# Reordering the start-up of the dense phase (first transforms, high/low splits and first products) half by half

A Trainium2 kernel in raw Bass, reviewed for correctness before it was run.

## The reference

~~~python
import numpy as np
import jax
import jax.numpy as jnp
def _softmax(x, axis=-1):
    return jax.nn.softmax(x, axis=axis)
def _gelu(x):
    return jax.nn.gelu(x, approximate=True)
def _silu(x):
    return jax.nn.silu(x)
def _sigmoid(x):
    return jax.nn.sigmoid(x)
def _layernorm(x, axis=-1, eps=1e-5):
    m = jnp.mean(x, axis=axis, keepdims=True)
    v = jnp.var(x, axis=axis, keepdims=True)
    return (x - m) / jnp.sqrt(v + eps)
def _scatter_add(tgt, idx, src, axis=0):
    return tgt.at[idx].add(src)
def _segment_sum(src, seg, n):
    return jax.ops.segment_sum(src, seg, n)
kernel_name = 'mk_conv_preact_d1_conv_nchw256_d2cb5a'
def setup_inputs(seed: int = 0):
    np.random.seed(seed)
    _w = jnp.asarray
    def _rec_inputs():
        import jax
        import jax.numpy as jnp
        _gk = jax.random.key(seed)
        x = -0.0003957 + 1 * jax.random.normal(jax.random.fold_in(_gk, 1), (16, 256, 56, 56), jnp.float32)
        return x
    x = _rec_inputs()
    def _L0_conv_setup():
        import jax, jax.numpy as jnp
        import numpy as np
        DIM, K, B, H, W = (256, 7, 16, 56, 56)
        EPS = 1e-05
        def _conv(x, w, pad, groups=1):
            return jax.lax.conv_general_dilated(x, w, window_strides=(1, 1), padding=[(pad, pad), (pad, pad)], dimension_numbers=('NCHW', 'OIHW', 'NCHW'), feature_group_count=groups)
        def _bn(x, g, b, m, v):
            scale = g / jnp.sqrt(v + EPS)
            bias = b - m * scale
            return x * scale[None, :, None, None] + bias[None, :, None, None]
        def _silu(x):
            return x * jax.nn.sigmoid(x)
        key = jax.random.key(seed)
        ks = jax.random.split(key, 12)
        f = lambda k_, shp, s=0.05: jax.random.normal(k_, shp, jnp.float32) * s
        d = {'x': jax.random.normal(ks[0], (B, DIM, H, W), jnp.float32), 'w3': f(ks[1], (DIM, DIM, 3, 3)), 'g1': 1.0 + f(ks[2], (DIM,)), 'b1': f(ks[3], (DIM,)), 'm1': f(ks[4], (DIM,)), 'v1': jax.random.uniform(ks[4], (DIM,), jnp.float32) + 0.5, 'w1': f(ks[5], (DIM, DIM, 1, 1)), 'g2': 1.0 + f(ks[6], (DIM,)), 'b2': f(ks[7], (DIM,)), 'm2': f(ks[8], (DIM,)), 'v2': jax.random.uniform(ks[8], (DIM,), jnp.float32) + 0.5, 'dw7': f(ks[9], (DIM, 1, 7, 7)), 'dwk': f(ks[10], (DIM, 1, K, K)), 'g3': 1.0 + f(ks[11], (DIM,)), 'b3': f(ks[11], (DIM,)), 'm3': f(ks[11], (DIM,)), 'v3': jax.random.uniform(ks[11], (DIM,), jnp.float32) + 0.5}
        return d
    _L0_conv_all = _L0_conv_setup()
    _L0_conv_in = {k: v for k, v in _L0_conv_all.items() if k in ('w3', 'g1', 'b1', 'm1', 'v1', 'w1', 'g2', 'b2', 'm2', 'v2', 'dw7', 'dwk', 'g3', 'b3', 'm3', 'v3', )}
    del _L0_conv_all
    return {
        "x": x,
        "L0_conv_w3": _L0_conv_in["w3"],
        "L0_conv_g1": _L0_conv_in["g1"],
        "L0_conv_b1": _L0_conv_in["b1"],
        "L0_conv_m1": _L0_conv_in["m1"],
        "L0_conv_v1": _L0_conv_in["v1"],
        "L0_conv_w1": _L0_conv_in["w1"],
        "L0_conv_g2": _L0_conv_in["g2"],
        "L0_conv_b2": _L0_conv_in["b2"],
        "L0_conv_m2": _L0_conv_in["m2"],
        "L0_conv_v2": _L0_conv_in["v2"],
        "L0_conv_dw7": _L0_conv_in["dw7"],
        "L0_conv_dwk": _L0_conv_in["dwk"],
        "L0_conv_g3": _L0_conv_in["g3"],
        "L0_conv_b3": _L0_conv_in["b3"],
        "L0_conv_m3": _L0_conv_in["m3"],
        "L0_conv_v3": _L0_conv_in["v3"],
    }
def reference(x, L0_conv_w3, L0_conv_g1, L0_conv_b1, L0_conv_m1, L0_conv_v1, L0_conv_w1, L0_conv_g2, L0_conv_b2, L0_conv_m2, L0_conv_v2, L0_conv_dw7, L0_conv_dwk, L0_conv_g3, L0_conv_b3, L0_conv_m3, L0_conv_v3):
    import jax
    import jax.numpy as jnp
    def _L0_conv_ref(x, w3, g1, b1, m1, v1, w1, g2, b2, m2, v2, dw7, dwk, g3, b3, m3, v3):
        import jax, jax.numpy as jnp
        import numpy as np
        DIM, K, B, H, W = (256, 7, 16, 56, 56)
        EPS = 1e-05
        def _conv(x, w, pad, groups=1):
            return jax.lax.conv_general_dilated(x, w, window_strides=(1, 1), padding=[(pad, pad), (pad, pad)], dimension_numbers=('NCHW', 'OIHW', 'NCHW'), feature_group_count=groups)
        def _bn(x, g, b, m, v):
            scale = g / jnp.sqrt(v + EPS)
            bias = b - m * scale
            return x * scale[None, :, None, None] + bias[None, :, None, None]
        def _silu(x):
            return x * jax.nn.sigmoid(x)
        rep = _silu(_bn(_conv(x, w3, 1), g1, b1, m1, v1) + _bn(_conv(x, w1, 0), g2, b2, m2, v2))
        y = rep + _conv(x, dw7, 3, groups=DIM) + _conv(x, dwk, K // 2, groups=DIM)
        return _silu(_bn(y, g3, b3, m3, v3))
    def _gn(v, G=32, eps=1e-5):
        B_, C_, H_, W_ = v.shape
        g = v.reshape(B_, G, C_ // G, H_, W_)
        m = jnp.mean(g, axis=(2, 3, 4), keepdims=True)
        s = jnp.var(g, axis=(2, 3, 4), keepdims=True)
        return ((g - m) / jnp.sqrt(s + eps)).reshape(v.shape)
    def _ln_c(v, eps=1e-6):
        m = jnp.mean(v, axis=1, keepdims=True)
        s = jnp.var(v, axis=1, keepdims=True)
        return (v - m) / jnp.sqrt(s + eps)
    def _ln_t(v, eps=1e-5):
        m = jnp.mean(v, axis=-1, keepdims=True)
        s = jnp.var(v, axis=-1, keepdims=True)
        return (v - m) / jnp.sqrt(s + eps)
    def _to_tokens(v):
        B_, C_, H_, W_ = v.shape
        return v.reshape(B_, C_, H_ * W_).transpose(0, 2, 1)
    def _from_tokens(t, like):
        B_, C_, H_, W_ = like.shape
        return t.transpose(0, 2, 1).reshape(B_, C_, H_, W_)
    x = x + _L0_conv_ref(_gn(x), L0_conv_w3, L0_conv_g1, L0_conv_b1, L0_conv_m1, L0_conv_v1, L0_conv_w1, L0_conv_g2, L0_conv_b2, L0_conv_m2, L0_conv_v2, L0_conv_dw7, L0_conv_dwk, L0_conv_g3, L0_conv_b3, L0_conv_m3, L0_conv_v3)
    return x
_drawn_inputs = setup_inputs
def setup_inputs(seed=0):
    import zlib
    import numpy as np
    out = dict(_drawn_inputs(seed))
    spreads = {}
    factors = {'L0_conv_b1': 3.752,
     'L0_conv_m1': 3.216,
     'L0_conv_g2': 3.666,
     'L0_conv_b2': 3.26,
     'L0_conv_m2': 3.269,
     'L0_conv_b3': 3.17,
     'L0_conv_m3': 3.018}
    for name, (base, spread) in spreads.items():
        noise = np.random.default_rng([zlib.crc32(name.encode()), seed]).standard_normal(out[name].shape)
        drawn = base * np.exp(spread * noise) if base else spread * noise
        out[name] = jnp.asarray(drawn.astype(out[name].dtype))
    for name, factor in factors.items():
        out[name] = (out[name] * factor).astype(out[name].dtype)
    return out
~~~

## The kernel before

This version passed the check below.

Parts that the change does not touch are left out, as marked.

~~~python
from contextlib import ExitStack
import numpy as np
import concourse.bass as bass
from concourse import mybir
F32 = mybir.dt.float32
F16 = mybir.dt.float16
ALU = mybir.AluOpType
ACT = mybir.ActivationFunctionType
AXX = mybir.AxisListType.X
P = 128
B, C, H, W = 16, 256, 56, 56
HW = H * W
CT = C // P
GROUP_C = C // 32
GN_EPS = 1e-5
BN_EPS = 1e-5
XS = 32.0
WS = 256.0
K7 = 7
R7 = K7 // 2
PITCH = W + R7
REACH = R7 * PITCH + R7
OUT_BLOCKS = -(-(PITCH * (H - 1) + W) // P)
TAP_BLOCKS = 4
LEAD = REACH - P
IN_BLOCKS = OUT_BLOCKS + 1
STRIP = TAP_BLOCKS * P
VEC = STRIP + P
CC = 16
CHUNKS = C // CC
BH = B // 2
SG = 4
SGROUPS = CC // SG
IN_BATCHES = -(-IN_BLOCKS // 4)
HALF_BLOCKS = OUT_BLOCKS // 2
KW = 6
WPAD = W + 2
STEP_ROWS = H // 2
X_ROWS = STEP_ROWS + 1
QUADS = STEP_ROWS // 4
N3 = QUADS * W
NT = STEP_ROWS * W
def strip_centre():
    return P + LEAD + P - 1
def build(nc, x, w3, g1, b1, m1, v1, w1, g2, b2, m2, v2, dw7, dwk, g3, b3, m3, v3, ident_d, gmat_d, out):
    root = ExitStack()
    def sb(ctx, name, shape, dt=F32):
        return ctx.enter_context(nc.sbuf_tensor(name, shape, dt))
    def sem(name):
        return root.enter_context(nc.semaphore(name))
    x3 = x.rearrange("b c h w -> b c (h w)")
    out3 = out.rearrange("b c h w -> b c (h w)")
    vec_d = nc.dram_tensor("strip_vectors", [C, 2, VEC], F16, kind="Internal").ap()
    dw_d = nc.dram_tensor("depthwise_out", [B, C, OUT_BLOCKS * P], F32, kind="Internal").ap()
    st_d = nc.dram_tensor("gn_stats", [B, C, 2], F32, kind="Internal").ap()
    with root:
        bank = [root.enter_context(nc.psum_tensor(f"bank{i}", [P, 512], F32)) for i in range(8)]
# ... lines 58 to 75 left out
def view(region, at, shape, dt=F32):
    n = int(np.prod(shape)) // (1 if dt == F32 else 2)
    flat = region[:, at:at + n]
    if dt != F32:
# ... lines 80 to 84 left out
def half_image(x3, st_d, b, h):
    r = 0 if h == 0 else STEP_ROWS - 1
    rows = x3[bass.ds(b, 1), :, r * W:(r + X_ROWS) * W].rearrange("a (k p) q -> p k (a q)", p=P)
    return rows, st_d[bass.ds(b, 1)].rearrange("a (k p) v -> p k (a v)", p=P)
def wait(eng, sem, value):
    if not isinstance(value, int) or value > 0:
        eng.wait_ge(sem, value)
def depthwise(nc, sb, sem, bank, mem, weights, ident_d, dw7, dwk, x3, vec_d, dw_d, st_d, gmat_d):
    T, CV, BK, GS = bank[0:2], bank[2:6], bank[6], bank[7]
    w3, w1, bn1, bn2, bn3 = weights
    ident, dw_scale = mem.ident, mem.dw_scale
    with ExitStack() as ctx:
# ... lines 97 to 99 left out
        D = [view(mem.low, 2 * IN_BLOCKS * P, [2, CC, IN_BLOCKS * B], F16)[0],
             view(mem.mid, 0, [2, CC, IN_BLOCKS * B], F16)[0]]
        S = [view(mem.mid, CC * IN_BLOCKS * B + g * SG * STRIP, [SG, 2, STRIP], F16)[0] for g in range(SGROUPS)]
# ... lines 103 to 110 left out
        Y = [sb(ctx, f"Y{s}", [P, 2, OUT_BLOCKS, CC * BH]) for s in range(2)]
        O = [sb(ctx, f"O{q}", [P, HALF_BLOCKS * P]) for q in range(2)]
# ... lines 113 to 167 left out
        def has(n, last):
            return not isinstance(n, int) or n <= last
        def in_blocks(k):
            return range(4 * k, min(4 * k + 4, IN_BLOCKS))
        IN_SLOTS = [(h, k) for h in range(2) for k in range(IN_BATCHES)]
        OUT_SLOTS = [(h, q, range(4 * k, min(4 * k + 4, HALF_BLOCKS))) for h in range(2) for q in range(2)
                     for k in range(4)]
        BATCHES = [(co, ci, k) for co in range(CT) for k in range(KW) for ci in range(CT)]
        BN_STEPS = 12
        WEIGHT_STEPS = [33, 50]
        FILTER_STEPS = 11
        block = ctx.enter_context(nc.Block())
        @block.gpsimd
        def _(pool):
            def load_x(n, h):
                wait(pool, xp_ready[h], n)
                src = x3[h * BH:(h + 1) * BH, bass.ds(n * CC, CC), :].rearrange("b c q -> c b q")
                pool.dma_start(Xa[h][:], src).then_inc(xa_loaded[h], 16)
# ... lines 186 to 207 left out
        def _(sp):
# ... lines 209 to 240 left out
            def step(n, m, s):
                for g in range(SGROUPS):
                    if has(n, CHUNKS - 2):
                        sp.wait_ge(cv_full[SG - 1], n * SGROUPS + g + 1)
                        load_strips(n + 1, g)
                    if not (isinstance(n, int) and n == 0):
                        store_out(n - 1, g)
                if has(n, CHUNKS - 3):
# ... lines 249 to 256 left out
        @block.tensor
        def _(pe):
            def group_mean(n, h):
                wait(pe, q_var[1 - h], n + h)
                pe.wait_ge(q_aggr[h], n + 1)
                nc.tensor.matmul(GS[:, 2 * h:2 * h + 1], gmat[:], mv[h][:, 0:1], start=True, stop=True
                                 ).then_inc(q_gmean[h], 1)
            def group_var(n, h):
                pe.wait_ge(q_dev[h], n + 1)
                nc.tensor.matmul(GS[:, 2 * h + 1:2 * h + 2], gmat[:], dev[h][:, 1:2], start=True, stop=True
                                 ).then_inc(q_gvar[h], 1)
            def transpose_in(n, slot):
                h, k = IN_SLOTS[slot]
                if k == 0:
                    pe.wait_ge(xp_ready[h], n + 1)
                wait(pe, t_low[slot % 2], n * 7 + slot // 2)
                for j, b in enumerate(in_blocks(k)):
                    last = nc.tensor.transpose(T[slot % 2][:, j * P:(j + 1) * P],
                                               Xp[h][:, b * P:(b + 1) * P], ident[:])
                last.then_inc(t_full[slot % 2], 1)
            def transpose_out(n, s, slot):
                h, q, blocks = OUT_SLOTS[slot]
                if slot == 0:
                    for i in range(4):
                        pe.wait_ge(cv_free[i], (n + 1) * 4)
                wait(pe, bk_free, n * 16 + slot)
                for j, b in enumerate(blocks):
                    last = nc.tensor.transpose(BK[:, j * P:(j + 1) * P],
                                               Y[s][:, h, q * HALF_BLOCKS + b, :], ident[:])
                last.then_inc(bk_full, 1)
            def convolve(n, s, c):
                if c == 0:
                    for i in range(2):
                        pe.wait_ge(t_low[i], (n + 1) * 7)
                if c % SG == 0:
                    pe.wait_ge(s_loaded[c // SG], (n + 1) * 16)
                wait(pe, cv_free[c % 4], n * 4 + c // 4)
                strip, data, acc = S[c // SG], D[s], CV[c % 4]
                n_out = OUT_BLOCKS * B
                for z, (hs, hd) in enumerate(((0, 0), (0, 1), (1, 0))):
                    for j in (1, 2, 0, 3):
                        lo = B if j == 0 else 0
                        hi = n_out - B if j == 3 else n_out
                        last = nc.tensor.matmul(
                            acc[:, lo:hi], strip[:, c % SG, hs, j * P:(j + 1) * P],
                            data[:, hd, c, lo + (j - 1) * B:hi + (j - 1) * B],
                            start=(z == 0 and j == 1), stop=(z == 2 and j == 3))
                last.then_inc(cv_full[c % 4], 1)
            pe.wait_ge(s_const, 32)
            group_mean(0, 0)
            group_var(0, 0)
# ... lines 308 to 318 left out
            def step(n, m, s):
                first = isinstance(n, int) and n == 0
                for c in range(CC):
                    convolve(n, s, c)
                    if first and c == 0:
                        group_var(1, 1)
                    if not first:
                        transpose_out(n - 1, 1 - s, c)
                    if c < len(IN_SLOTS) and has(n, CHUNKS - 2):
                        transpose_in(n + 1, c)
                    if has(n, CHUNKS - 3):
# ... lines 330 to 333 left out
            def weights_batch(n):
                co, ci, k = BATCHES[n]
                pe.wait_ge(w_step, WEIGHT_STEPS[co])
                wait(pe, wt_low[n % 2], n // 2)
                for d in range(3):
                    last = nc.tensor.transpose(T[n % 2][:, d * P:(d + 1) * P],
                                               wk[:, co, k, d, ci * P:(ci + 1) * P], ident[:])
                last.then_inc(wt_full[n % 2], 1)
            chunks(pe, step)
            for n in range(len(BATCHES)):
                if n < CC:
# ... lines 345 to 347 left out
        def _(act):
# ... lines 349 to 360 left out
            def take_out(n, slot):
                h, q, blocks = OUT_SLOTS[slot]
                if slot % 4 == 0:
                    wait(act, o_stored[q], (n * 2 + h) * 16)
                act.wait_ge(bk_full, n * 16 + slot + 1)
                dst = O[q][:, blocks[0] * P:(blocks[-1] + 1) * P].rearrange("p (k m) -> p k m", m=P)
# ... lines 367 to 382 left out
            def step(n, m, s):
                first = isinstance(n, int) and n == 0
                for c in range(CC):
                    if c in (9, 13) and has(n, CHUNKS - 3):
                        group_std(n + 2, c // 4 - 2)
                    take_conv(n, s, c)
                    if not first:
                        take_out(n - 1, c)
                    if c < len(IN_SLOTS) and has(n, CHUNKS - 2):
                        take_high(n + 1, 1 - s, c)
            chunks(act, step)
            for n, (co, ci, k) in enumerate(BATCHES):
                if n < CC:
                    take_out(CHUNKS - 1, n)
                act.wait_ge(wt_full[n % 2], n // 2 + 1)
                nc.scalar.copy(wt[:, ci, k, :, 0, co * P:(co + 1) * P],
                               T[n % 2][:, 0:3 * P].rearrange("p (d m) -> p d m", m=P)).then_inc(wt_high[n % 2], 1)
        @block.vector
        def _(dve):
# ... lines 402 to 409 left out
            def stat_deviation(n, m, s, h):
                dve.wait_ge(q_gmean[h], n + 1)
                wait(dve, st_stored[s], m * 32)
                wait(dve, xp_ready[h], n)
                nc.vector.tensor_scalar(neg[h][:], GS[:, 2 * h:2 * h + 1], -1.0, None, ALU.mult)
                nc.vector.tensor_tensor(dev[h][:, 0:1], mv[h][:, 0:1], GS[:, 2 * h:2 * h + 1], ALU.subtract
# ... lines 416 to 423 left out
            def normalise(n, s, h):
# ... lines 425 to 436 left out
                slot = IN_BATCHES * (h + 1) - 1
                if not (isinstance(n, int) and n == 0):
                    dve.wait_ge(t_full[slot % 2], n * 7 - 7 + slot // 2 + 1)
                dst = Xp[h][:, LEAD:LEAD + H * PITCH].rearrange("p (y x) -> p y x", x=PITCH)[:, :, 0:W]
                nc.vector.tensor_scalar(dst, Xa[h][:].rearrange("p (y x) -> p y x", x=W), neg[h][:],
                                        st[s][h][:, 1:2], ALU.add, ALU.mult).then_inc(xp_ready[h], 1)
            def take_low(n, s, slot):
                h, k = IN_SLOTS[slot]
                nb = len(in_blocks(k))
                dve.wait_ge(t_high[slot % 2], n * 7 + slot // 2 + 1)
                def part(z):
                    return D[s][:, z].rearrange("p c (k b) -> p k c b", b=B)[:, 4 * k:4 * k + nb, :, h * BH:(h + 1) * BH]
                src = T[slot % 2][:, 0:nb * P].rearrange("p (k c b) -> p k c b", c=CC, b=BH)
                nc.vector.tensor_tensor(part(1), src, part(0), ALU.subtract).then_inc(t_low[slot % 2], 1)
            def prepare_filters():
                done = 0
                def link(ins, hold=True):
                    nonlocal done
                    ins.then_inc(s_filter, 1)
                    done += 1
                    if hold:
                        dve.wait_ge(s_filter, done)
                link(nc.vector.memset(vec[:], 0.0), False)
                dve.wait_ge(s_dw, 32)
                link(nc.vector.tensor_tensor(dwa[:], dwa[:], dwb[:], ALU.add))
                link(nc.vector.tensor_reduce(dmax[:], dwa[:], AXX, ALU.max), False)
                link(nc.vector.tensor_reduce(dmin[:], dwa[:], AXX, ALU.min))
                link(nc.vector.scalar_tensor_tensor(dmax[:], dmin[:], -1.0, dmax[:], ALU.mult, ALU.max))
# ... lines 465 to 472 left out
                link(nc.vector.tensor_copy(vech[:, :, 0, :], vec[:]))
                link(nc.vector.tensor_tensor(vech[:, :, 1, :], vec[:], vech[:, :, 0, :], ALU.subtract), False)
                assert done == FILTER_STEPS
            done = 0
            v, ts, tt, stt = nc.vector, nc.vector.tensor_scalar, nc.vector.tensor_tensor, \
                nc.vector.scalar_tensor_tensor
            def link(ins, hold=True):
                nonlocal done
                ins.then_inc(w_step, 1)
# ... lines 482 to 484 left out
            def bn_variance():
                dve.wait_ge(bn_loaded, 16 * 12)
                link(ts(pn[:, :, 3, :], pn[:, :, 3, :], BN_EPS, None, ALU.add), False)
            def prepare_bn():
                var = pn[:, :, 3, :]
# ... lines 490 to 497 left out
                link(tt(pn[:, :, 1, :], pn[:, :, 1, :], pn[:, :, 2, :], ALU.subtract))
                link(tt(mem.bias1[:], pn[:, 0, 1, :], pn[:, 1, 1, :], ALU.add), False)
                link(v.tensor_copy(mem.bias3[:], pn[:, 2, 1, :]), False)
                link(v.tensor_copy(mem.fold3[:], fold[:, 2, :]), False)
                assert done == BN_STEPS
            def prepare_weights():
                dve.wait_ge(w_loaded, 32)
                for k in range(CT):
                    link(ts(wn[:, k], wn[:, k], fold[:, 0, k:k + 1], None, ALU.mult))
                    link(stt(wn[:, k, :, 4], wc[:, k], fold[:, 1, k:k + 1], wn[:, k, :, 4], ALU.mult, ALU.add),
                         False)
                dve.wait_ge(w_step, done)
                dve.wait_ge(cv_full[3], 4 * (CHUNKS - 1))
                for k in range(CT):
                    flat = wn[:, k].rearrange("p i t -> p (i t)")
                    one = slice(k, k + 1)
                    link(v.tensor_reduce(wmax[:, one], flat, AXX, ALU.max), False)
                    link(v.tensor_reduce(wmin[:, one], flat, AXX, ALU.min))
                    link(stt(wmax[:, one], wmin[:, one], -1.0, wmax[:, one], ALU.mult, ALU.max))
                    link(ts(wmax[:, one], wmax[:, one], 1e-30, None, ALU.max))
                    link(ts(mem.scale1[:, one], wmax[:, one], 1.0 / (WS * XS), None, ALU.mult), False)
                    link(v.reciprocal(winv[:, one], wmax[:, one]))
                    taps = wn[:, k].rearrange("p i (y x) -> p y x i", x=3)
                    link(ts(wk[:, k, 5], taps[:, 2], winv[:, one], WS, ALU.mult, ALU.mult), False)
                    link(ts(wk[:, k, 0], taps[:, 0], winv[:, one], WS / 4, ALU.mult, ALU.mult), False)
                    link(ts(wh, taps[:, 1], winv[:, one], WS / 6, ALU.mult, ALU.mult))
                    link(ts(ws, wk[:, k, 5], -1.0 / 6, None, ALU.mult))
                    link(stt(ws, wk[:, k, 0], -4.0 / 6, ws, ALU.mult, ALU.add))
                    link(tt(wk[:, k, 1], ws, wh, ALU.subtract), False)
                    link(tt(wk[:, k, 2], ws, wh, ALU.add))
                    link(ts(ws, wk[:, k, 5], 1.0 / 6, None, ALU.mult))
                    link(stt(ws, wk[:, k, 0], 1.0 / 6, ws, ALU.mult, ALU.add))
                    link(stt(wk[:, k, 3], wh, 0.5, ws, ALU.mult, ALU.add), False)
                    link(stt(wk[:, k, 4], wh, -0.5, ws, ALU.mult, ALU.add))
                    assert done == WEIGHT_STEPS[k]
# ... lines 533 to 577 left out
            def step(n, m, s):
                for c in range(CC):
                    if c in (4, 8) and has(n, CHUNKS - 3):
                        stat_pieces_done(n + 2, c // 4 - 1)
                    if c < len(IN_SLOTS) and has(n, CHUNKS - 2):
                        take_low(n + 1, 1 - s, c)
                    if has(n, CHUNKS - 3):
# ... lines 585 to 595 left out
                        if c in (10, 14):
                            normalise(n + 2, s, c // 14)
                if isinstance(n, int) and n == 0:
                    prepare_bn()
            chunks(dve, step)
            prepare_weights()
            for n, (co, ci, k) in enumerate(BATCHES):
                dve.wait_ge(wt_high[n % 2], n // 2 + 1)
                dst = wt[:, ci, k, :, :, co * P:(co + 1) * P]
                nc.vector.tensor_tensor(dst[:, :, 1], T[n % 2][:, 0:3 * P].rearrange("p (d m) -> p d m", m=P),
                                        dst[:, :, 0], ALU.subtract).then_inc(wt_low[n % 2], 1)
def dense(nc, sb, sem, bank, mem, x3, dw_d, st_d, out3):
    ctx = ExitStack()
    with ctx:
        wt, stp = mem.wt, mem.stp
        dw_scale, scale1, bias1, fold3, bias3 = mem.dw_scale, mem.scale1, mem.bias1, mem.fold3, mem.bias3
        X = [view(mem.stage, h * CT * X_ROWS * W, [CT, X_ROWS, W])[0] for h in range(2)]
# ... lines 613 to 629 left out
        U = [sb(ctx, f"U{h}", [P, 2, CT, KW, QUADS, WPAD], F16) for h in range(2)]
# ... lines 631 to 636 left out
        xn_ready = [sem(f"xn_ready{c}") for c in range(CT)]
        t_ready = sem("transform_sums")
        u_ready = [sem(f"u_ready{c}") for c in range(CT)]
        u_high = [sem(f"u_high{c}") for c in range(CT)]
        u_low = [sem(f"u_low{c}") for c in range(CT)]
        full = [sem(f"product_full{k}") for k in range(KW)]
        free = [sem(f"product_free{k}") for k in range(KW - 1)]
# ... lines 644 to 646 left out
        z_ready = [sem(f"z_ready{c}") for c in range(CT)]
        f_ready = [sem(f"f_ready{c}") for c in range(CT)]
        sum_ready = [sem(f"sum_ready{c}") for c in range(CT)]
        out_stored = [sem(f"out_stored{c}") for c in range(CT)]
        dwt_loaded = [sem(f"dwt_loaded{c}") for c in range(CT)]
        xr_loaded = [sem(f"xr_loaded{c}") for c in range(CT)]
        ORDER = (1, 2, 3, 4, 0, 5)
        HALVES = 2
        PER = KW // HALVES
        T_STEPS = 6
        def slot_bank(g, i):
            return bank[(g * KW + i) % 8]
        def images(eng, image):
            image(0, True)
            with eng.Fori(1, B - 1) as b:
                image(b, True)
            image(B - 1, False)
        def previous(b, h, c):
            if c == 1:
                return b * 2 + h, h, b, 0
            if isinstance(b, int) and b == 0 and h == 0:
                return None
            return b * 2 + h - 1, 1 - h, (b if h else b - 1), 1
        block = ctx.enter_context(nc.Block())
        @block.sync
        def _(sp):
            def load_x(b, h):
                rows, stats = half_image(x3, st_d, b, h)
                sp.dma_start(X[h].rearrange("p k y x -> p k (y x)"), rows).then_inc(x_loaded[h], 16)
                sp.dma_start(stp[h][:], stats).then_inc(x_loaded[h], 16)
            def load_tile(b, h, c):
                k = b * 2 + h
                wait(sp, z_ready[c], k)
                src = dw_d[bass.ds(b, 1), c * P:(c + 1) * P, h * STEP_ROWS * PITCH:(h + 1) * STEP_ROWS * PITCH]
                sp.dma_start(dwt[c][:], src.rearrange("a p q -> p (a q)")).then_inc(dwt_loaded[c], 16)
                wait(sp, sum_ready[c], k)
                src = x3[bass.ds(b, 1), c * P:(c + 1) * P, h * NT:(h + 1) * NT]
                sp.dma_start(xr[c][:], src.rearrange("a p q -> p (a q)")).then_inc(xr_loaded[c], 16)
            def store(k, h, b, c):
                sp.wait_ge(sum_ready[c], k + 1)
                dst = out3[bass.ds(b, 1), c * P:(c + 1) * P, h * NT:(h + 1) * NT]
                sp.dma_start(dst.rearrange("a p q -> p (a q)"), rep[c][:]).then_inc(out_stored[c], 16)
            def image(b, more):
                for h in range(2):
                    if more:
                        for c in range(CT):
                            sp.wait_ge(xn_ready[c], b * 2 + h + 1)
                        load_x(b + 1, h)
                    for c in range(CT):
                        load_tile(b, h, c)
                        if before := previous(b, h, c):
                            store(*before)
            images(sp, image)
            store(2 * B - 1, 1, B - 1, 1)
            for c in range(CT):
                sp.wait_ge(out_stored[c], 16 * 2 * B)
        @block.gpsimd
        def _(pool):
            def add_residual(k, h, b, c):
                pool.wait_ge(f_ready[c], k + 1)
                pool.wait_ge(xr_loaded[c], k * 16 + 16)
                nc.gpsimd.tensor_tensor(rep[c][:], rep[c][:], xr[c][:], ALU.add).then_inc(sum_ready[c], 1)
            for c in range(CT):
                nc.gpsimd.memset(xn[c][:], 0.0).then_inc(pad_zero, 1)
            def image(b, more):
                for h in range(2):
                    for c in range(CT):
                        if before := previous(b, h, c):
                            add_residual(*before)
            images(pool, image)
            add_residual(2 * B - 1, 1, B - 1, 1)
        @block.tensor
        def _(pe):
            def image(b, more):
                for h in range(2):
                    for c in range(CT):
                        pe.wait_ge(u_low[c], (b * 2 + h + 1) * HALVES)
                    for c in range(CT):
                        g = h * CT + c
                        for i, k in enumerate(ORDER):
                            j, back = (i - 2, 1) if i >= 2 else (i + 4, 2)
                            if j == KW - 1:
                                wait(pe, y_ready[(g - back) % CT], b * 2 + (g - back) // CT + 1)
                            else:
                                wait(pe, free[ORDER[j]], b * 4 + g - back + 1)
                            acc = slot_bank(g, i)[:, 0:N3]
                            n = 0
                            for ci in range(CT):
                                for dx in range(3):
                                    for zw, zx in ((0, 0), (0, 1), (1, 0)):
                                        last = nc.tensor.matmul(
                                            acc, wt[:, ci, k, dx, zw, c * P:(c + 1) * P],
                                            U[h][:, zx, ci, k, :, dx:dx + W],
                                            start=(n == 0), stop=(n == 9 * CT - 1))
                                        n += 1
                            last.then_inc(full[k], 1)
            images(pe, image)
        @block.scalar
        def _(act):
            def normalise(b, h, c):
                if c == 0:
                    wait(act, x_loaded[h], b * 32)
                wait(act, u_ready[c], (b * 2 + h) * HALVES)
                nc.scalar.activation(xn[c][:, 1:X_ROWS + 1, 1:W + 1], X[h][:, c], ACT.Identity,
                                     bias=stp[h][:, c, 0:1], scale=stp[h][:, c, 1:2]).then_inc(xn_ready[c], 1)
            def take_high(k, h, c, half):
                act.wait_ge(u_ready[c], k * HALVES + half + 1)
                wait(act, full[ORDER[-1]], k * CT - CT)
                ks = slice(half * PER, (half + 1) * PER)
                nc.scalar.copy(U[h][:, 0, c, ks].rearrange("p k y x -> p (k y x)"),
                               Uf[c][:, ks].rearrange("p k y x -> p (k y x)")).then_inc(u_high[c], 1)
            def take_product(b, h, c, i):
                k = ORDER[i]
                act.wait_ge(full[k], b * 4 + h * CT + c + 1)
                wait(act, y_ready[c], b * 2 + h)
                nc.scalar.copy(first[c][i // 2][:].rearrange("p y x -> p (y x)"),
                               slot_bank(h * CT + c, i)[:, 0:N3]).then_inc(free[k], 1)
            def activate_first(k, h, b, c):
                act.wait_ge(y_ready[c], k + 1)
                wait(act, out_stored[c], k * 16)
                nc.scalar.activation(rep[c][:], y[c][:].rearrange("p q r x -> p (q r x)"), ACT.Silu,
                                     bias=bias1[:, c:c + 1], scale=scale1[:, c:c + 1]).then_inc(rep_ready[c], 1)
            def activate_last(k, h, b, c):
                act.wait_ge(z_ready[c], k + 1)
                nc.scalar.activation(rep[c][:], rep[c][:], ACT.Silu, bias=bias3[:, c:c + 1],
                                     scale=fold3[:, c:c + 1]).then_inc(f_ready[c], 1)
            act.wait_ge(pad_zero, CT)
            for c in range(CT):
                normalise(0, 0, c)
            for c in range(CT):
                for half in range(HALVES):
                    take_high(0, 0, c, half)
            for c in range(CT):
                normalise(0, 1, c)
            def image(b, more):
                for h in range(2):
                    for c in range(CT):
                        before = previous(b, h, c)
                        if before:
                            activate_first(*before)
                        take_product(b, h, c, 0)
                        if more or h == 0:
                            take_high(b * 2 + h + 1, 1 - h, c, 0)
                        if before:
                            activate_last(*before)
                        take_product(b, h, c, 2)
                        if more or h == 0:
                            take_high(b * 2 + h + 1, 1 - h, c, 1)
                        if more:
                            normalise(b + 1, h, c)
            images(act, image)
            activate_first(2 * B - 1, 1, B - 1, 1)
            activate_last(2 * B - 1, 1, B - 1, 1)
        @block.vector
        def _(dve):
            def transform(k, h, c, part):
                d = [xn[c][:, h + j:h + j + 4 * QUADS - 3:4, :] for j in range(6)]
                t = [tmp[i][:] for i in range(4)]
                u = [Uf[c][:, j] for j in range(KW)]
                n = (k * CT + c) * T_STEPS
                stt = nc.vector.scalar_tensor_tensor
                if part == 0:
                    dve.wait_ge(xn_ready[c], k + 1)
                    wait(dve, u_low[c], k * HALVES)
                    wait(dve, u_ready[1 - c], (k + c) * HALVES)
                    stt(t[0], d[2], -4.0, d[4], ALU.mult, ALU.add).then_inc(t_ready, 1)
                    stt(t[1], d[1], -4.0, d[3], ALU.mult, ALU.add).then_inc(t_ready, 1)
                    stt(t[2], d[2], -5.0, d[4], ALU.mult, ALU.add).then_inc(t_ready, 1)
                    dve.wait_ge(t_ready, n + 2)
                    nc.vector.tensor_tensor(u[1], t[0], t[1], ALU.add)
                    nc.vector.tensor_tensor(u[2], t[0], t[1], ALU.subtract)
                    dve.wait_ge(t_ready, n + 3)
                    stt(u[0], d[0], 4.0, t[2], ALU.mult, ALU.add).then_inc(u_ready[c], 1)
                else:
                    stt(t[3], d[3], -5.0, d[5], ALU.mult, ALU.add).then_inc(t_ready, 1)
                    dve.wait_ge(u_ready[c], k * HALVES + 1)
                    nc.vector.tensor_tensor(t[0], d[4], d[2], ALU.subtract).then_inc(t_ready, 1)
                    nc.vector.tensor_tensor(t[1], d[3], d[1], ALU.subtract).then_inc(t_ready, 1)
                    dve.wait_ge(t_ready, n + 6)
                    stt(u[3], t[1], 2.0, t[0], ALU.mult, ALU.add)
                    stt(u[4], t[1], -2.0, t[0], ALU.mult, ALU.add)
                    stt(u[5], d[1], 4.0, t[3], ALU.mult, ALU.add).then_inc(u_ready[c], 1)
            def take_low(k, h, c, half):
                dve.wait_ge(u_high[c], k * HALVES + half + 1)
                ks = slice(half * PER, (half + 1) * PER)
                high, low = (U[h][:, z, c, ks].rearrange("p k y x -> p (k y x)") for z in range(2))
                nc.vector.tensor_tensor(low, Uf[c][:, ks].rearrange("p k y x -> p (k y x)"), high,
                                        ALU.subtract).then_inc(u_low[c], 1)
            def product(h, c, i):
                return slot_bank(h * CT + c, i)[:, 0:N3].rearrange("p (y x) -> p y x", x=W)
            def pair(b, h, c, i):
                g = b * 4 + h * CT + c + 1
                if i == 0 and (before := previous(b, h, c)):
                    dve.wait_ge(y_ready[1 - c], before[0] + 1)
                dve.wait_ge(free[ORDER[i]], g)
                dve.wait_ge(full[ORDER[i + 1]], g)
                a = first[c][i // 2][:]
                nc.vector.tensor_tensor(sums[i // 2][:], a, product(h, c, i + 1), ALU.add)
                nc.vector.tensor_tensor(diffs[i // 2][:], a, product(h, c, i + 1), ALU.subtract
                                        ).then_inc(free[ORDER[i + 1]], 1)
            def rows(b, h, c):
                (p, r), (q, s) = (x[:] for x in sums), (x[:] for x in diffs)
                dve.wait_ge(free[ORDER[3]], b * 4 + h * CT + c + 1)
                wait(dve, rep_ready[c], b * 2 + h)
                stt = nc.vector.scalar_tensor_tensor
                nc.vector.tensor_tensor(y[c][:, :, 0], p, r, ALU.add).then_inc(y_part[c], 1)
                stt(y[c][:, :, 3], s, 8.0, q, ALU.mult, ALU.add).then_inc(y_part[c], 1)
                stt(y[c][:, :, 1], s, 2.0, q, ALU.mult, ALU.add)
                stt(y[c][:, :, 2], r, 4.0, p, ALU.mult, ALU.add)
            def last_rows(b, h, c):
                g = b * 4 + h * CT + c + 1
                dve.wait_ge(y_part[c], (b * 2 + h) * 2 + 2)
                dve.wait_ge(full[0], g)
                nc.vector.tensor_tensor(y[c][:, :, 0], y[c][:, :, 0], product(h, c, 4), ALU.add
                                        ).then_inc(free[0], 1)
                dve.wait_ge(full[5], g)
                nc.vector.tensor_tensor(y[c][:, :, 3], y[c][:, :, 3], product(h, c, 5), ALU.add
                                        ).then_inc(y_ready[c], 1)
            def add_depthwise(k, h, b, c):
                dve.wait_ge(rep_ready[c], k + 1)
                dve.wait_ge(dwt_loaded[c], k * 16 + 16)
                v = rep[c][:].rearrange("p (y x) -> p y x", x=W)
                dwv = dwt[c][:].rearrange("p (y x) -> p y x", x=PITCH)[:, :, 0:W]
                nc.vector.scalar_tensor_tensor(v, dwv, dw_scale[:, c:c + 1], v, ALU.mult, ALU.add
                                               ).then_inc(z_ready[c], 1)
            for c in range(CT):
                for half in range(HALVES):
                    transform(0, 0, c, half)
                for half in range(HALVES):
                    take_low(0, 0, c, half)
            def image(b, more):
                for h in range(2):
                    for c in range(CT):
                        prepare = more or h == 0
                        k = b * 2 + h + 1
                        if prepare:
                            transform(k, 1 - h, c, 0)
                        if before := previous(b, h, c):
                            add_depthwise(*before)
                        pair(b, h, c, 0)
                        if prepare:
                            transform(k, 1 - h, c, 1)
                            take_low(k, 1 - h, c, 0)
                        pair(b, h, c, 2)
                        rows(b, h, c)
                        if prepare:
                            take_low(k, 1 - h, c, 1)
                        last_rows(b, h, c)
            images(dve, image)
            add_depthwise(2 * B - 1, 1, B - 1, 1)
_NAMES = ["x"] + ["L0_conv_" + n for n in ("w3", "g1", "b1", "m1", "v1", "w1", "g2", "b2", "m2", "v2",
                                           "dw7", "dwk", "g3", "b3", "m3", "v3")]
def kernel(**inputs):
    import numpy as _np
    import concourse.bacc as _bacc
    from concourse import mybir as _mybir
    from concourse.bass_utils import run_bass_kernel_spmd as _run
    nc = _bacc.Bacc("TRN2", target_bir_lowering=False, num_devices=1)
    arrays, args = {}, []
    p = _np.arange(P)
    consts = {
        "ident": _np.eye(P, dtype=_np.float32),
        "gmat": ((p[:, None] // (GROUP_C * BH) == p[None, :] // (GROUP_C * BH))
                 & (p[:, None] % BH == p[None, :] % BH)).astype(_np.float32) / _np.float32(GROUP_C),
    }
    for name in _NAMES + list(consts):
        a = _np.ascontiguousarray(inputs[name] if name in inputs else consts[name])
        arrays[f"in_{name}"] = a
        args.append(nc.dram_tensor(f"in_{name}", a.shape, _mybir.dt.from_np(a.dtype), kind="ExternalInput").ap())
    args.append(nc.dram_tensor("out_0", (B, C, H, W), F32, kind="ExternalOutput").ap())
    build(nc, *args)
    r = _run(nc, [arrays], core_ids=[0])
    return r.results[0]["out_0"]
~~~

## The change

The dense phase begins with a serial prologue: both channel tiles go through all six Winograd rows and both high/low splits before the tensor engine gets its first operand. The change walks the prologue half by half, doing rows 0–2 of both channel tiles first and then rows 3–5. The first two products, which use rows 1 and 2, can then start once the first halves of both tiles are split. The `ahead` flag gives the prologue its own semaphore targets, and the tensor engine takes its second wait just before the third product.

~~~diff
--- before.py
+++ after.py
@@ -718,13 +718,17 @@
         @block.tensor
         def _(pe):
             def image(b, more):
                 for h in range(2):
+                    start = isinstance(b, int) and b == 0 and h == 0
                     for c in range(CT):
-                        pe.wait_ge(u_low[c], (b * 2 + h + 1) * HALVES)
+                        pe.wait_ge(u_low[c], 1 if start else (b * 2 + h + 1) * HALVES)
                     for c in range(CT):
                         g = h * CT + c
                         for i, k in enumerate(ORDER):
+                            if start and c == 0 and i == 2:
+                                for ci in range(CT):
+                                    pe.wait_ge(u_low[ci], HALVES)
                             j, back = (i - 2, 1) if i >= 2 else (i + 4, 2)
                             if j == KW - 1:
                                 wait(pe, y_ready[(g - back) % CT], b * 2 + (g - back) // CT + 1)
                             else:
@@ -772,10 +776,10 @@
                                      scale=fold3[:, c:c + 1]).then_inc(f_ready[c], 1)
             act.wait_ge(pad_zero, CT)
             for c in range(CT):
                 normalise(0, 0, c)
-            for c in range(CT):
-                for half in range(HALVES):
+            for half in range(HALVES):
+                for c in range(CT):
                     take_high(0, 0, c, half)
             for c in range(CT):
                 normalise(0, 1, c)
             def image(b, more):
@@ -798,18 +802,18 @@
             activate_first(2 * B - 1, 1, B - 1, 1)
             activate_last(2 * B - 1, 1, B - 1, 1)
         @block.vector
         def _(dve):
-            def transform(k, h, c, part):
+            def transform(k, h, c, part, ahead=False):
                 d = [xn[c][:, h + j:h + j + 4 * QUADS - 3:4, :] for j in range(6)]
                 t = [tmp[i][:] for i in range(4)]
                 u = [Uf[c][:, j] for j in range(KW)]
-                n = (k * CT + c) * T_STEPS
+                n = c * 3 + part * 6 if ahead else (k * CT + c) * T_STEPS + part * 3
                 stt = nc.vector.scalar_tensor_tensor
                 if part == 0:
                     dve.wait_ge(xn_ready[c], k + 1)
                     wait(dve, u_low[c], k * HALVES)
-                    wait(dve, u_ready[1 - c], (k + c) * HALVES)
+                    wait(dve, u_ready[1 - c], c if ahead else (k + c) * HALVES)
                     stt(t[0], d[2], -4.0, d[4], ALU.mult, ALU.add).then_inc(t_ready, 1)
                     stt(t[1], d[1], -4.0, d[3], ALU.mult, ALU.add).then_inc(t_ready, 1)
                     stt(t[2], d[2], -5.0, d[4], ALU.mult, ALU.add).then_inc(t_ready, 1)
                     dve.wait_ge(t_ready, n + 2)
@@ -818,12 +822,15 @@
                     dve.wait_ge(t_ready, n + 3)
                     stt(u[0], d[0], 4.0, t[2], ALU.mult, ALU.add).then_inc(u_ready[c], 1)
                 else:
                     stt(t[3], d[3], -5.0, d[5], ALU.mult, ALU.add).then_inc(t_ready, 1)
-                    dve.wait_ge(u_ready[c], k * HALVES + 1)
+                    if ahead:
+                        dve.wait_ge(u_ready[1 - c], 1 + c)
+                    else:
+                        dve.wait_ge(u_ready[c], k * HALVES + 1)
                     nc.vector.tensor_tensor(t[0], d[4], d[2], ALU.subtract).then_inc(t_ready, 1)
                     nc.vector.tensor_tensor(t[1], d[3], d[1], ALU.subtract).then_inc(t_ready, 1)
-                    dve.wait_ge(t_ready, n + 6)
+                    dve.wait_ge(t_ready, n + 3)
                     stt(u[3], t[1], 2.0, t[0], ALU.mult, ALU.add)
                     stt(u[4], t[1], -2.0, t[0], ALU.mult, ALU.add)
                     stt(u[5], d[1], 4.0, t[3], ALU.mult, ALU.add).then_inc(u_ready[c], 1)
             def take_low(k, h, c, half):
@@ -868,12 +875,12 @@
                 v = rep[c][:].rearrange("p (y x) -> p y x", x=W)
                 dwv = dwt[c][:].rearrange("p (y x) -> p y x", x=PITCH)[:, :, 0:W]
                 nc.vector.scalar_tensor_tensor(v, dwv, dw_scale[:, c:c + 1], v, ALU.mult, ALU.add
                                                ).then_inc(z_ready[c], 1)
-            for c in range(CT):
-                for half in range(HALVES):
-                    transform(0, 0, c, half)
-                for half in range(HALVES):
+            for half in range(HALVES):
+                for c in range(CT):
+                    transform(0, 0, c, half, ahead=True)
+                for c in range(CT):
                     take_low(0, 0, c, half)
             def image(b, more):
                 for h in range(2):
                     for c in range(CT):
~~~

## The check

The check is the build for the chip, then a run in the instruction-level simulator with its race detector on. The run must end, and the outputs must be finite and agree with the reference within bounds. The ways it can end:

A. it passes
B. a data race: two accesses to the same memory (SBUF, PSUM or DRAM) that nothing orders, a PSUM bank conflict among them
C. a semaphore race: a wait that different increments can meet, or an increment or clear that is not ordered with a wait and can change what the wait sees
D. deadlock or hang: instructions wait on each other for ever, whether the build finds the cycle, the simulator stops, or the run times out
E. NaN or inf turns up in an output or on the way
F. wrong values: finite, but they differ from the reference by more than the check allows
G. a read of memory that was never written or still holds another tile's data, or an access out of bounds
H. the build refuses the kernel: no space, an operand or instruction that the hardware rules do not allow, or a check of the builder such as low-precision accumulation
I. the chip stops the program with an error

## The review, before the run

**DVE order after the change.** The prologue runs T(c0,p0), T(c1,p0), L(c0,0), L(c1,0), T(c0,p1), T(c1,p1), L(c0,1), L(c1,1).

**Counts on `t_ready`: safe.** Each part adds 3. The bases `c * 3 + part * 6` give 0, 3, 6, 9, and the prologue total is 12. The steady formula for k=1, c=0 also starts at 12. Part 1 now waits `n + 3` with `part * 3` already in `n`, which equals the old `n + 6`.

**`u_ready`, `u_high`, `u_low`: safe.** Each ends the prologue at 2 per channel tile, as before. ACT now takes its highs half-outer in the same order DVE produces them, so the engines do not block each other. `normalise(0, 1, c)` still waits for `u_ready[c]` to reach 2, so `xn[c]` is not overwritten before both parts have read it.

**PE: safe.** `u_low[c] >= 1` for both tiles covers rows 0–2, high and low, because `take_low` itself waited on `u_high`. `ORDER[0:2]` is rows 1 and 2. At `i == 2` PE waits for 2 on both tiles before it touches row 3. Writes to rows 3–5 of `U[0]` are disjoint from the early reads. At g=0 the bank waits evaluate to zero or less, as before.

**`Uf`: safe.** Part 1 writes rows 3–5 while ACT and `take_low` read rows 0–2.

**`tmp`, shared by both channel tiles: the doubtful place.**
- `t[0..2]` in T(c1,p0): `wait(dve, u_ready[1 - c], c if ahead ...)` waits for `u_ready[0] >= 1`. That is the last reader in T(c0,p0), so this is closed.
- `t[0]`, `t[1]` in T(c0,p1): the wait for `u_ready[1] >= 1` precedes the writes. Closed.
- `t[0]`, `t[1]` in T(c1,p1): the wait for `u_ready[0] >= 2` precedes the writes. Closed.
- `t[3]` in T(c1,p1): **not closed.** T(c0,p1) ends with `stt(u[5], d[1], 4.0, t[3], ...).then_inc(u_ready[c], 1)`, which reads `t[3]`. The next DVE instruction is T(c1,p1)'s `stt(t[3], d[3], -5.0, d[5], ...)`, which overwrites the same bytes. The wait that would order them, `dve.wait_ge(u_ready[1 - c], 1 + c)`, stands two lines after that write. The last earlier wait is `t_ready >= 9`, which is met before `u[5]` is issued.

In the old order this pair was covered. Part 0 of tile 1 waited for `u_ready[0] >= 2` before any of its work, so part 1 could write `t[3]` without a wait of its own. Interleaving the parts weakened the part 0 wait to 1, and nothing replaced it for `t[3]`.

**Does a write after a read on one engine count?** On silicon the in-order vector pipe probably reads `t[3]` before the next instruction writes it, so the values would likely be right. The race detector may demand a semaphore all the same. The kernel consistently pays for such waits. Part 1 waits on `u_ready[c]` before reusing `t[0]`, `pair` waits on `y_ready[1 - c]` before reusing `sums` and `diffs`, and `stat_deviation` waits on `xp_ready[h]` before rewriting `neg`. All of these are DVE waiting on DVE to protect a reader. No visible vector code reuses a buffer without one, so there is no evidence that the detector excuses the pair.

**Steady state: safe.** T(1,c0,p0) waits for `u_ready[1] >= 2`, which closes all of `tmp`. Every later part 1 is covered by its own part 0.

**Numerics, shapes, reads of unwritten memory:** the arithmetic and operands are unchanged, and every `t` and `u` slice is written before it is read.

Least trust: the first line of the `else` branch in `transform` when `ahead` is set and c is 1.

A 0.27, B 0.66, C 0.02, D 0.02, E 0.005, F 0.01, G 0.005, H 0.005, I 0.005.

Forecast: B.

## The result

The version failed with a data race.

~~~text
RaceCondition: Single-core race (core 0)
WRITE(mid) without proper synchronization with prior op READ(mid) which is DVE instruction #906, but this WRITE is only synchronized with DVE instructions through #903.
Prior Instruction I-7517 : DVE TensorScalarPtr out=[dt.float32@Uf0_set+2030:[[2436, 128], [1, 406]]] in=[dt.float32@mid_set+9274:[[15104, 128], [232, 7], [1, 58]], 4, dt.float32@mid_set+14030:[[15104, 128], [1, 406]]] op0=AluOpType.mult reverse0=False op1=AluOpType.add reverse1=False apply_transpose=False is_tensor_scalar_addr=False is_scalar_tensor_tensor=True is_tensor_tensor_scan=False negate_second_output=False  update:S[u_ready0]++1
Current Instruction I-7518 : DVE TensorScalarPtr out=[dt.float32@mid_set+14030:[[15104, 128], [1, 406]]] in=[dt.float32@mid_set+11188:[[15104, 128], [232, 7], [1, 58]], -5, dt.float32@mid_set+11304:[[15104, 128], [232, 7], [1, 58]]] op0=AluOpType.mult reverse0=False op1=AluOpType.add reverse1=False apply_transpose=False is_tensor_scalar_addr=False is_scalar_tensor_tensor=True is_tensor_tensor_scan=False negate_second_output=False  update:S[transform_sums]++1
~~~

## The repair

A later version passed the same check. Against the failing version:

~~~diff
--- before.py
+++ after.py
@@ -701,19 +701,20 @@
             for c in range(CT):
                 sp.wait_ge(out_stored[c], 16 * 2 * B)
         @block.gpsimd
         def _(pool):
             def add_residual(k, h, b, c):
                 pool.wait_ge(f_ready[c], k + 1)
                 pool.wait_ge(xr_loaded[c], k * 16 + 16)
                 nc.gpsimd.tensor_tensor(rep[c][:], rep[c][:], xr[c][:], ALU.add).then_inc(sum_ready[c], 1)
             for c in range(CT):
-                nc.gpsimd.memset(xn[c][:], 0.0).then_inc(pad_zero, 1)
+                nc.gpsimd.memset(xn[c][:, 0:STEP_ROWS + 3:STEP_ROWS + 2, :], 0.0).then_inc(pad_zero, 1)
+                nc.gpsimd.memset(xn[c][:, 1:X_ROWS + 1, 0:WPAD:WPAD - 1], 0.0).then_inc(pad_zero, 1)
             def image(b, more):
                 for h in range(2):
                     for c in range(CT):
                         if before := previous(b, h, c):
                             add_residual(*before)
             images(pool, image)
             add_residual(2 * B - 1, 1, B - 1, 1)
         @block.tensor
         def _(pe):
@@ -768,19 +769,18 @@
             def activate_first(k, h, b, c):
                 act.wait_ge(y_ready[c], k + 1)
                 wait(act, out_stored[c], k * 16)
                 nc.scalar.activation(rep[c][:], y[c][:].rearrange("p q r x -> p (q r x)"), ACT.Silu,
                                      bias=bias1[:, c:c + 1], scale=scale1[:, c:c + 1]).then_inc(rep_ready[c], 1)
             def activate_last(k, h, b, c):
                 act.wait_ge(z_ready[c], k + 1)
                 nc.scalar.activation(rep[c][:], rep[c][:], ACT.Silu, bias=bias3[:, c:c + 1],
                                      scale=fold3[:, c:c + 1]).then_inc(f_ready[c], 1)
-            act.wait_ge(pad_zero, CT)
             for c in range(CT):
                 normalise(0, 0, c)
             for half in range(HALVES):
                 for c in range(CT):
                     take_high(0, 0, c, half)
             for c in range(CT):
                 normalise(0, 1, c)
             def image(b, more):
                 for h in range(2):
@@ -816,22 +816,22 @@
                     stt(t[0], d[2], -4.0, d[4], ALU.mult, ALU.add).then_inc(t_ready, 1)
                     stt(t[1], d[1], -4.0, d[3], ALU.mult, ALU.add).then_inc(t_ready, 1)
                     stt(t[2], d[2], -5.0, d[4], ALU.mult, ALU.add).then_inc(t_ready, 1)
                     dve.wait_ge(t_ready, n + 2)
                     nc.vector.tensor_tensor(u[1], t[0], t[1], ALU.add)
                     nc.vector.tensor_tensor(u[2], t[0], t[1], ALU.subtract)
                     dve.wait_ge(t_ready, n + 3)
                     stt(u[0], d[0], 4.0, t[2], ALU.mult, ALU.add).then_inc(u_ready[c], 1)
                 else:
-                    stt(t[3], d[3], -5.0, d[5], ALU.mult, ALU.add).then_inc(t_ready, 1)
                     if ahead:
                         dve.wait_ge(u_ready[1 - c], 1 + c)
-                    else:
+                    stt(t[3], d[3], -5.0, d[5], ALU.mult, ALU.add).then_inc(t_ready, 1)
+                    if not ahead:
                         dve.wait_ge(u_ready[c], k * HALVES + 1)
                     nc.vector.tensor_tensor(t[0], d[4], d[2], ALU.subtract).then_inc(t_ready, 1)
                     nc.vector.tensor_tensor(t[1], d[3], d[1], ALU.subtract).then_inc(t_ready, 1)
                     dve.wait_ge(t_ready, n + 3)
                     stt(u[3], t[1], 2.0, t[0], ALU.mult, ALU.add)
                     stt(u[4], t[1], -2.0, t[0], ALU.mult, ALU.add)
                     stt(u[5], d[1], 4.0, t[3], ALU.mult, ALU.add).then_inc(u_ready[c], 1)
             def take_low(k, h, c, half):
                 dve.wait_ge(u_high[c], k * HALVES + half + 1)
@@ -870,18 +870,19 @@
                 nc.vector.tensor_tensor(y[c][:, :, 3], y[c][:, :, 3], product(h, c, 5), ALU.add
                                         ).then_inc(y_ready[c], 1)
             def add_depthwise(k, h, b, c):
                 dve.wait_ge(rep_ready[c], k + 1)
                 dve.wait_ge(dwt_loaded[c], k * 16 + 16)
                 v = rep[c][:].rearrange("p (y x) -> p y x", x=W)
                 dwv = dwt[c][:].rearrange("p (y x) -> p y x", x=PITCH)[:, :, 0:W]
                 nc.vector.scalar_tensor_tensor(v, dwv, dw_scale[:, c:c + 1], v, ALU.mult, ALU.add
                                                ).then_inc(z_ready[c], 1)
+            dve.wait_ge(pad_zero, 2 * CT)
             for half in range(HALVES):
                 for c in range(CT):
                     transform(0, 0, c, half, ahead=True)
                 for c in range(CT):
                     take_low(0, 0, c, half)
             def image(b, more):
                 for h in range(2):
                     for c in range(CT):
                         prepare = more or h == 0
~~~

## Which parts matter

Each of these was run through the same check:

- only the part of the repair at lines 710 to 710 (from `nc.gpsimd.memset(xn[c][:], 0.0).then_inc(pad_zero, 1)`) of the failing version: failed with a data race ("RaceCondition: Single-core race (core 0) / READ(mid) without proper synchronization with prior op WRITE(mid) which is Pool instruction #48, but this READ is only synchronized with Pool instructions through #46. / Prior Instruction I-5742 :  PL Memset out=[dt.float32@mid_set+11072:[[15104, 128], [58, 29], [57, 2]]] mode=Const constant=0  update:S[dense_padding_zeroed]++1")
- only the part of the repair at lines 777 to 777 (from `act.wait_ge(pad_zero, CT)`) of the failing version: failed with a data race ("RaceCondition: Single-core race (core 0) / WRITE(mid) without proper synchronization with prior op WRITE(mid) which is Pool instruction #45, but this WRITE is only synchronized with Pool instructions through #44. / Prior Instruction I-5739 :  PL Memset out=[dt.float32@mid_set+9216:[[15104, 128], [1, 1798]]] mode=Const constant=0  update:S[dense_padding_zeroed]++1")
- only the part of the repair at lines 825 to 828 (from `stt(t[3], d[3], -5.0, d[5], ALU.mult, ALU.add).then_inc(t_ready, 1)`) of the failing version: passed the check
- only the part of the repair at lines 879 to 879 (from `for half in range(HALVES):`) of the failing version: deadlocked ("DeadlockException: Deadlock detected! / simulate(): machine quiescent with 15 timeline(s) still parked — deadlock: /   core 0 I-5593: parked on SemWait { wait: SyncWait { sync_type: semaphore, id: 197, ant_name: Some("sum_ready0"), wait_mode: sem_ge_imm, wait_value: Some(1), wait_reg: None }, receive_overhead_ns: 0 }")

## Why

The fault is a write-after-read on the scratch tile `t[3]`, one of the four `tmp` tiles that both channel tiles share. Both accesses are on the vector engine.

After the change, the second half of the prologue runs part 1 of channel tile 0 and then, at once, part 1 of channel tile 1. Part 1 of tile 0 ends with `stt(u[5], d[1], 4.0, t[3], ALU.mult, ALU.add).then_inc(u_ready[c], 1)`, which reads `t[3]`. Part 1 of tile 1 begins with `stt(t[3], d[3], -5.0, d[5], ALU.mult, ALU.add).then_inc(t_ready, 1)`, which overwrites it. The wait that would order them, `dve.wait_ge(u_ready[1 - c], 1 + c)`, stands two lines below that write.

The message fits this pair.
- I-7517 writes `Uf0_set+2030`, which is row 5 at 406 elements a row. It reads `mid_set+14030` and increments `u_ready0`.
- I-7518 writes `mid_set+14030`. It reads `mid_set+11188` and `mid_set+11304`.
- A repair trial shows the whole-tile memset of `xn[0]` at `mid_set+9216` with 1798 elements. If `xn[1]` follows at 11014, the two reads are its rows 3 and 5, with 58 elements a row.

The instruction numbers fit as well. Part 1 issues six instructions: `t[3]`, `t[0]`, `t[1]`, `u[3]`, `u[4]`, `u[5]`. If `u[5]` is #906, then `t[1]` is #903. For tile 0, `n` is 0 * 3 + 1 * 6 = 6, so `dve.wait_ge(t_ready, n + 3)` waits for 9. The two earlier parts supplied 6 increments, and `t[1]` supplies the ninth. The engine has therefore waited through #903 and no further when it writes `t[3]` again.

The earlier version had this covered. Part 0 of tile 1 waited for `u_ready[1 - c]` to reach (0 + 1) * 2 = 2, which is the increment on `u[5]` of tile 0. The interleaved order lowers that wait to `c`, which is 1, and moves the stronger wait to a place after the `t[3]` write.

The cure is the part at lines 825 to 828, which passed the check alone. With `ahead` set, the wait now comes before the `t[3]` write. For tile 1 it is `u_ready[0] >= 2`, met only when `u[5]` of tile 0 completes. This is true ordering by a semaphore, so it does more than silence the check. Without `ahead` the order stays as it was. There the wait in part 0 covers all of `tmp`.

The other three parts have nothing to do with the fault. They zero only the border of `xn` and move the wait for that zeroing from the scalar engine to the vector engine, and they depend on one another.
- The memset part alone makes four increments while `act.wait_ge(pad_zero, CT)` still waits for two. The fourth memset then races with a read.
- Dropping the scalar engine's wait alone leaves the whole-tile memset unordered with a later write, which by the code is `normalise`.
- `dve.wait_ge(pad_zero, 2 * CT)` alone wants 4, and the unchanged memsets give 2. The vector engine stops before its first transform, so `rep` never reaches `add_residual`. The printed `sum_ready0` wait for 1 matches the first `store` in the sync engine's order, which is downstream of that stop.

The passing trial keeps every other line of the change, so the split wait on the tensor engine and the reordered high and low splits pass as written. What the evidence does not settle is whether the values would have been right with the race left in.

## On a chip

Nothing shown settles it. In the Trainium skill, "VectorE: DVE Perf Modes" reports stale reads when one vector instruction reads what the previous one wrote with no wait between them, but it gives no measurement for a write that follows a read. Both instructions use the same 406 elements in what looks like the same order, so harm seems unlikely, but that is an inference from the code.

## The review in hindsight

The review forecast B and named the pair that the tool printed. The deciding step was to take `tmp` slot by slot across the new order of parts, instead of accepting that a wait on `u_ready[1 - c]` exists in part 1. That showed `t[0]` and `t[1]` written after the wait and `t[3]` before it. Its statement that the last earlier wait is `t_ready >= 9` agrees with the tool's "only synchronized with DVE instructions through #903".

It also weighed the open question, whether the detector counts a same-engine write after a read, by the waits the kernel already pays in `pair`, `stat_deviation` and part 1. The run confirmed that reading.

One statement stays open. "On silicon the in-order vector pipe probably reads `t[3]` before the next instruction writes it" cites no source, and no run tested it.

## What to carry to other kernels

When a loop is interchanged so that two users of shared scratch alternate, list every scratch slot and, for each overwrite in the new order, find the last reader before it. Then check that a wait covering that reader stands above that overwrite, and not merely somewhere in the same block. Cover that one stage's wait used to supply for a later stage can be lost when its target is lowered. The race detector in this check reported the pair although reader and writer were consecutive instructions of the vector engine.
